# A change to a kernel

A Trainium2 kernel in Tile for eight cores. Each change is traced through the code before it is run; then its result is given, and at the end why.

## The inputs

From the reference program:

~~~python
kernel_name = 'mk_sandwich_d1_jaxref_r4_b998a3'
~~~

The reference program's inputs, by name, type and shape, before any split over the cores:

~~~text
L0_attn_x: bfloat16 [2, 2048, 256]
L0_attn_in_proj_W: bfloat16 [2048, 256]
L0_attn_in_proj_b: bfloat16 [2048]
L0_attn_conv_w: bfloat16 [512, 4]
L0_attn_conv_b: bfloat16 [512]
L0_attn_dyn_W: bfloat16 [96, 512]
L0_attn_dyn_b: bfloat16 [96]
L0_attn_dt_c: bfloat16 [32]
L0_attn_selB_W: bfloat16 [64, 512]
L0_attn_selC_W: bfloat16 [64, 512]
L0_attn_seldt_W: bfloat16 [32, 512]
L0_attn_beta_W: bfloat16 [32, 512]
L0_attn_beta_b: bfloat16 [32]
L0_attn_rg_W: bfloat16 [32, 512]
L0_attn_rg_b: bfloat16 [32]
L0_attn_ug_W: bfloat16 [32, 512]
L0_attn_ug_b: bfloat16 [32]
L0_attn_Q_W: bfloat16 [1024, 512]
L0_attn_out_W: bfloat16 [256, 512]
L0_attn_D: bfloat16 [512]
L0_attn_rms_w: bfloat16 [256]
L0_attn_gn_w: bfloat16 [512]
L0_attn_gn_b: bfloat16 [512]
L0_ffn_Wr: bfloat16 [256, 8]
L0_ffn_W1: bfloat16 [8, 256, 1024]
L0_ffn_b1: bfloat16 [8, 1024]
L0_ffn_W2: bfloat16 [8, 1024, 256]
L0_ffn_b2: bfloat16 [8, 256]
~~~

## The kernel

This version passes the check below.

~~~python
import numpy as np
import concourse.bass as bass
import concourse.tile as tile
from concourse import mybir
F32 = mybir.dt.float32
BF = mybir.dt.bfloat16
U32 = mybir.dt.uint32
AF = mybir.ActivationFunctionType
OP = mybir.AluOpType
AX = mybir.AxisListType
P = 128
H = 32
GROUPS = [list(range(8))]
def input_shard_spec():
    return {}
def _bitrev7(i):
    return int(format(i, "07b")[::-1], 2)
def _tables():
    ident = np.eye(P, dtype=np.float32)
    perm = np.zeros((P, P), np.float32)
    for i in range(P):
        perm[i, _bitrev7(i)] = 1.0
    gavg = np.zeros((P, P), np.float32)
    for i in range(P):
        for j in range(P):
            if i // 4 == j // 4:
                gavg[i, j] = 1.0 / 16.0
    import ml_dtypes
    constb = np.concatenate([ident, perm, -ident], axis=1).astype(ml_dtypes.bfloat16)
    h = np.arange(H, dtype=np.float32)
    rope = (np.float32(1.0) / np.power(np.float32(10000.0), h / np.float32(H))).astype(np.float32)
    per = np.zeros((8, P, 240), np.float32)
    for core in range(8):
        q, b = core % 4, core // 4
        t = (q * 512 + np.arange(512, dtype=np.float32)).reshape(P, 4)
        per[core, :, :128] = (t[:, :, None] * rope[None, None, :]).reshape(P, 128)
        per[core, :, 128] = 0.0 if q == 0 else 1.0
        per[core, :, 129 + q] = 1.0
        for r in range(8):
            per[core, :, 133 + r] = 1.0 if r // 4 == b else 0.0
        for r in range(8):
            per[core, :, 144 + r] = 1.0 if r // 4 == b and r % 4 < q else 0.0
        for k in range(3):
            if k >= q:
                per[core, :, 152 + 24 * k:152 + 24 * k + 4] = 1.0
                per[core, :, 152 + 24 * k + 16:152 + 24 * k + 20] = 1.0
    return constb, gavg, per
def kernel(tc, ins, outs):
    nc = tc.nc
    V, S, T, G = nc.vector, nc.scalar, nc.tensor, nc.gpsimd
    out = outs[0]
    A = {k[len("L0_attn_"):]: v for k, v in ins.items() if k.startswith("L0_attn_")}
    Ff = {k[len("L0_ffn_"):]: v for k, v in ins.items() if k.startswith("L0_ffn_")}
    constb_np, const_np, per_np = _tables()
    constb_d = nc.inline_tensor(constb_np, name="constb")
    const_d = nc.inline_tensor(const_np, name="constt")
    per_d = nc.inline_tensor(per_np.reshape(8 * P, 240), name="pert")
    def tt(o, a, b, op, eng=V):
        return eng.tensor_tensor(o, a, b, op)
    def bc(ap, axis, n):
        ap = ap.unsqueeze(axis)
        shp = list(ap.shape)
        shp[axis] = n
        return ap.broadcast_to(shp)
    from contextlib import ExitStack
    with ExitStack() as st:
        one = st.enter_context(tc.sbuf_pool(name="one", bufs=1))
        scr = st.enter_context(tc.sbuf_pool(name="scr", bufs=2))
        scw = st.enter_context(tc.sbuf_pool(name="scw", bufs=4))
        ps = st.enter_context(tc.psum_pool(name="ps", bufs=8))
        def sb(shape, dt, name, pool=one, tag=None):
            return pool.tile(shape, dt, name=name, tag=tag or name)
        def pst(shape, dt, name="psb"):
            return ps.tile(shape, dt, name=name, tag="psb")
        def mm(o, l, r, first, last):
            T.matmul(o, l, r, start=first, stop=last)
        constb = sb([P, 384], BF, "constb")
        nc.scalar.dma_start(out=constb[:], in_=constb_d[:, :])
        wnat = sb([P, 16, 256], BF, "wnat", tag="a8")
        def wload(q, g):
            q.dma_start(out=wnat[:, 4 * g:4 * g + 4, :],
                        in_=A["in_proj_W"][512 * g:512 * g + 512, :].rearrange("(n p) k -> p n k", p=P))
        wload(nc.scalar, 3)
        pid = nc.sync.partition_id()
        eps = sb([P, 2], F32, "eps")
        V.memset(eps[:, 0:1], 1e-11)
        V.memset(eps[:, 1:2], 1e-5)
        warm = sb([1, 1], F32, "warm")
        S.activation(warm[:], eps[0:1, 1:2], AF.Abs_reciprocal_sqrt)
        xf = A["x"].flatten_outer_dims() if hasattr(A["x"], "flatten_outer_dims") else A["x"][:, :, :].flatten_outer_dims()
        xs = sb([P, 4, 256], BF, "xs")
        nc.sync.dma_start(out=xs[:], in_=xf[bass.ds(pid * 512, 512), :].rearrange("(c r) d -> c r d", r=4))
        xh = sb([4, 256], BF, "xh")
        hoff = (pid * 512 + 4092) % 4096
        nc.sync.dma_start(out=xh[:], in_=xf[bass.ds(hoff, 4), :])
        bz = A["in_proj_b"]
        rmsn = sb([2, P], BF, "rmsn")
        parn = sb([P, 6, 4], BF, "parn")
        cwn = sb([P, 4, 4], BF, "cwn")
        bkr = sb([1, 1024], BF, "bkr")
        NS = 352
        brow = sb([1, NS], BF, "brow")
        V.memset(brow[:], 0.0)
        dtrow = sb([1, 32], BF, "dtrow")
        nc.gpsimd.dma_start(out=rmsn[:], in_=A["rms_w"][:].rearrange("(k p) -> k p", p=P))
        nc.gpsimd.dma_start(out=cwn[:], in_=A["conv_w"][:, :].rearrange("(p t) j -> p t j", t=4))
        for n, src in [(5, bz[1536:2048]), (0, A["conv_b"][:])]:
            nc.gpsimd.dma_start(out=parn[:, n, :], in_=src.rearrange("(p t) -> p t", t=4))
        nc.gpsimd.dma_start(out=bkr[:], in_=bz[512:1536].unsqueeze(0))
        nc.gpsimd.dma_start(out=brow[0:1, 0:32], in_=A["dyn_b"][0:32].unsqueeze(0))
        nc.gpsimd.dma_start(out=brow[0:1, 64:96], in_=A["beta_b"][:].unsqueeze(0))
        nc.gpsimd.dma_start(out=brow[0:1, 96:128], in_=A["rg_b"][:].unsqueeze(0))
        nc.gpsimd.dma_start(out=brow[0:1, 128:160], in_=A["ug_b"][:].unsqueeze(0))
        nc.gpsimd.dma_start(out=brow[0:1, 160:224], in_=A["dyn_b"][32:96].unsqueeze(0))
        nc.gpsimd.dma_start(out=dtrow[:], in_=A["dt_c"][:].unsqueeze(0))
        for n, src in [(4, bz[0:512]), (1, A["D"][:]), (2, A["gn_w"][:]), (3, A["gn_b"][:])]:
            nc.gpsimd.dma_start(out=parn[:, n, :], in_=src.rearrange("(p t) -> p t", t=4))
        wload(nc.sync, 1)
        wload(nc.sync, 2)
        per = sb([P, 240], F32, "per")
        nc.sync.dma_start(out=per[:], in_=per_d[bass.ds(pid * P, P), :])
        snat = sb([P, 3, 512], BF, "snat", tag="e4")
        row = 0
        for w, lo, hi in [("dyn_W", 0, 32), ("seldt_W", 0, 32), ("beta_W", 0, 32), ("rg_W", 0, 32),
                          ("ug_W", 0, 32), ("dyn_W", 32, 96), ("selB_W", 0, 32), ("selB_W", 32, 64), ("selC_W", 0, 64)]:
            n, o = row // 128, row % 128
            nc.sync.dma_start(out=snat[o:o + hi - lo, n, :], in_=A[w][lo:hi, :])
            row += hi - lo
        wload(nc.sync, 0)
        qnat = sb([P, 8, 512], BF, "qnat", tag="b8")
        for g in range(2):
            nc.sync.dma_start(out=qnat[:, 4 * g:4 * g + 4, :],
                              in_=A["Q_W"][512 * g:512 * g + 512, :].rearrange("(n p) k -> p n k", p=P))
        onat = sb([P, 2, 512], BF, "onat", tag="g2")
        nc.sync.dma_start(out=onat[:], in_=A["out_W"][:, :].rearrange("(n p) k -> p n k", p=P))
        gavg_t = sb([P, 128], F32, "gavg")
        nc.sync.dma_start(out=gavg_t[:], in_=const_d[:, :])
        gavg = gavg_t[:]
        wr = sb([P, 2, 8], BF, "wr")
        nc.sync.dma_start(out=wr[:], in_=Ff["Wr"][:, :].rearrange("(k p) e -> p k e", p=P))
        b1n = sb([64, 128], BF, "b1n")
        nc.sync.dma_start(out=b1n[:], in_=Ff["b1"][:, :].rearrange("e (f p) -> (e f) p", p=P))
        ident = constb[:, 0:128]
        perm = constb[:, 128:256]
        nident = constb[:, 256:384]
        ones_r = sb([1, P], BF, "ones_r")
        V.memset(ones_r[:], 1.0)
        ones_c = sb([P, 1], BF, "ones_c")
        V.memset(ones_c[:], 1.0)
        par = sb([P, 6, 4], F32, "par")
        PIX = {"cb": 0, "D": 1, "gw": 2, "gb": 3, "bz": 4, "bv": 5}
        rmsp = sb([P, 2], F32, "rmsp")
        def pc(nm, k):
            return par[:, PIX[nm], k:k + 1]
        WT = sb([P, 2, 4, 512], BF, "WT", tag="WT8")
        def wgroup(g, engs):
            for kk in range(2):
                p1 = pst([P, 4, 128], BF)
                for n in range(4):
                    T.transpose(p1[:, n, :], wnat[:, g + n, kk * 128:(kk + 1) * 128], ident)
                if g in (0, 12):
                    gi = 0 if g == 0 else 3
                    engs[kk](WT[:, kk, gi, :].rearrange("p (t q) -> p q t", t=4),
                             p1[:].rearrange("p n (q t) -> p (n q) t", t=4))
                else:
                    h0 = 16 if g == 8 else 0
                    for i in range(2):
                        engs[kk](WT[:, kk, 1 + i, :].rearrange("p (d h) -> p h d", h=H)[:, h0:h0 + 16, :],
                                 p1[:].rearrange("p n (h d i) -> p i (n h) d", h=4, i=2)[:, i, :, :])
        p1 = pst([P, 2], BF)
        T.transpose(p1[:], rmsn[:], ident[0:2, 0:2])
        S.copy(rmsp[:], p1[:])
        pw = pst([P, 384], F32)
        for _ in range(3):
            mm(pw[:], ident, constb[:], True, True)
        wgroup(12, (S.copy, S.copy))
        pw = pst([P, 384], F32)
        for _ in range(4):
            mm(pw[:], ident, constb[:], True, True)
        st6 = sb([P, 4, 6], F32, "st6")
        mv = sb([P, 4, 2], F32, "mv")
        mvh = sb([4, 2], F32, "mvh")
        st6h = sb([4, 6], F32, "st6h")
        rs8 = sb([P, 2, 4], F32, "rs8")
        rsh = sb([4, 1], F32, "rsh")
        xn = sb([P, 4, 256], BF, "xn", tag="h2")
        xnh = sb([4, 256], BF, "xnh")
        for r in range(4):
            V.bn_stats(st6[:, r, :], xs[:, r, :])
            V.bn_aggr(mv[:, r, :], st6[:, r, :])
            S.activation(rs8[:, 0, r:r + 1], mv[:, r, 1:2], AF.Abs_reciprocal_sqrt, bias=eps[:, 0:1], scale=1.0 + 1e-6)
        V.bn_stats(st6h[:], xh[:])
        V.bn_aggr(mvh[:], st6h[:])
        S.activation(rsh[:], mvh[:, 1:2], AF.Abs_reciprocal_sqrt, bias=eps[0:4, 0:1], scale=1.0 + 1e-6)
        for r in range(4):
            V.tensor_scalar(xn[:, r, :], xs[:, r, :], mv[:, r, 0:1], rs8[:, 0, r:r + 1], OP.subtract, OP.mult)
        V.tensor_scalar(xnh[:], xh[:], mvh[:, 0:1], rsh[:], OP.subtract, OP.mult)
        S.activation(rs8[:, 1, :], mv[:, :, 1], AF.Abs_reciprocal_sqrt, bias=eps[:, 1:2])
        wgroup(4, (S.copy, S.copy))
        pw = pst([P, 384], F32)
        for _ in range(3):
            mm(pw[:], ident, constb[:], True, True)
        xnT = sb([P, 2, 512], BF, "xnT")
        for kk in range(2):
            p1 = pst([P, 512], BF)
            for r in range(4):
                T.transpose(p1[:, r * 128:(r + 1) * 128], xn[:, r, kk * 128:(kk + 1) * 128], ident)
            if kk == 0:
                S.activation(xnT[:, kk, :], p1[:], AF.Copy, scale=rmsp[:, kk:kk + 1])
            else:
                V.tensor_scalar(xnT[:, kk, :], p1[:], rmsp[:, kk:kk + 1], None, OP.mult)
        xhT = sb([P, 2, 4], BF, "xhT")
        p1 = pst([P, 2, 4], BF)
        for kk in range(2):
            T.transpose(p1[:, kk, :], xnh[:, kk * 128:(kk + 1) * 128], ident[0:4, 0:4])
        for kk in range(2):
            V.tensor_scalar(xhT[:, kk, :], p1[:, kk, :], rmsp[:, kk:kk + 1], None, OP.mult)
        cw = sb([P, 4, 4], F32, "cw")
        V.tensor_copy(cw[:], cwn[:])
        V.tensor_copy(par[:, 5], parn[:, 5])
        V.tensor_copy(par[:, 0], parn[:, 0])
        diag = sb([P, 4, 4, P], BF, "diag", tag="d4")
        for t in range(4):
            for j in range(4):
                V.tensor_scalar(diag[:, j, t, :], ident, cw[:, t, j:j + 1], None, OP.mult)
        Vp = sb([P, 4, 7, 130], BF, "Vp", tag="v4")
        p2 = pst([P, 4, 4], F32)
        for t in range(4):
            for kk in range(2):
                mm(p2[:, t, :], WT[:, kk, 3, t * 128:(t + 1) * 128], xhT[:, kk, :], kk == 0, kk == 1)
        for t in range(4):
            V.tensor_scalar(Vp[:, t, 3:7, 0], p2[:, t, :], pc("bv", t), per[:, 128:129], OP.add, OP.mult)
        uT = sb([P, 4, 512], BF, "uT")
        for t in range(4):
            p1 = pst([P, 512], F32)
            for kk in range(2):
                mm(p1[:], WT[:, kk, 3, t * 128:(t + 1) * 128], xnT[:, kk, :], kk == 0, kk == 1)
            pv = p1[:].rearrange("p (r c) -> p r c", r=4)
            if t % 2 == 0:
                S.activation(Vp[:, t, 3:7, 1:129], pv, AF.Identity, bias=pc("bv", t))
            else:
                V.tensor_scalar(Vp[:, t, 3:7, 1:129], pv, pc("bv", t), None, OP.add)
            V.tensor_copy(Vp[:, t, 0:3, 1:129], Vp[:, t, 4:7, 0:128])
        wgroup(8, (S.copy, S.copy))
        sT = sb([P, 4, NS], BF, "sT")
        for n, rows in ((0, 128), (1, 128), (2, 96)):
            p1 = pst([P, 4, 128], BF)
            for t in range(4):
                T.transpose(p1[:, t, 0:rows], snat[0:rows, n, t:512:4], ident[0:rows, 0:rows])
            S.copy(sT[:, :, n * 128:n * 128 + rows], p1[:, :, 0:rows])
        wgroup(0, (V.tensor_copy, V.tensor_copy))
        Kt = sb([P, 2, 4, 512], BF, "Kt", tag="a8")
        def kproj(r):
            for i in range(2):
                p1 = pst([P, 512], F32)
                for kk in range(2):
                    mm(p1[:], xnT[:, kk, r * 128:(r + 1) * 128], WT[:, kk, 1 + i, :], kk == 0, False)
                mm(p1[:].rearrange("p (d h) -> p d h", h=H), ones_r[:],
                   bkr[:].rearrange("o (h d i) -> o i d h", h=H, i=2)[:, i], False, True)
                S.copy(Kt[:, i, r, :], p1[:])
        kproj(0)
        for t in range(4):
            p1 = pst([P, 4, 128], F32)
            for j in range(4):
                mm(p1[:], diag[:, j, t, :], Vp[:, t, j:j + 4, 1:129], j == 0, j == 3)
            S.activation(uT[:, t, :], p1[:].rearrange("p r c -> p (r c)"), AF.Silu, bias=pc("cb", t))
        pdt = pst([P, H], F32)
        mm(pdt[:], ones_r[:], dtrow[:], True, True)
        dtc = sb([P, H], F32, "dtc")
        hp = sb([P, 4, NS], F32, "hp")
        hps = [pst([P, NS], F32) for _ in range(4)]
        for r in range(4):
            mm(hps[r][:], ones_r[:], brow[:], True, False)
        for t in range(4):
            for r in range(4):
                mm(hps[r][:], uT[:, t, r * 128:(r + 1) * 128], sT[:, t, :], False, t == 3)
        asp = sb([P, 4, 64], F32, "asp")
        gts = sb([P, 4, 96], F32, "gts")
        S.activation(dtc[:], pdt[:], AF.Softplus)
        for r in range(4):
            S.activation(asp[:, r, :], hps[r][:, 0:64], AF.Softplus)
            V.tensor_copy(hp[:, r, :], hps[r][:])
        S.activation(gts[:], hp[:, :, 64:160], AF.Tanh, scale=0.5)
        for r in range(1, 4):
            kproj(r)
        ut = sb([P, 4, 512], BF, "ut", tag="u4")
        for r in range(4):
            p1 = pst([P, 512], BF)
            for t in range(4):
                T.transpose(p1[:, t * 128:(t + 1) * 128], uT[:, t, r * 128:(r + 1) * 128], ident)
            S.copy(ut[:, r, :].rearrange("p (a t h) -> p h a t", t=4, h=H), p1[:].rearrange("p (t h a) -> p h a t", t=4, h=H))
        big = sb([P, 16384], BF, "big", tag="big")
        S5 = big[:, 0:6144].rearrange("p (s r c) -> p s r c", s=3, r=4)
        YY = big[:, 6144:12288].rearrange("p (q i j c) -> p q i j c", q=2, i=2, j=3)
        L128 = big[:, 12288:15360].rearrange("p (i j c) -> p i j c", i=2, j=3)
        sa1 = big[:, 15360:16384].rearrange("p (i c) -> p i c", i=2)
        def hs(name, tag=None):
            return sb([P, 4, H], F32, "h_" + name, tag="h_" + (tag or name))
        def hcol(o):
            return hp[:, :, o:o + 32]
        V.tensor_scalar(gts[:], gts[:], 0.5, 0.5, OP.mult, OP.add)
        alpha, sdt = asp[:, :, 0:32], asp[:, :, 32:64]
        beta, rg, ug = gts[:, :, 0:32], gts[:, :, 32:64], gts[:, :, 64:96]
        sB = hp[:, :, 224:288].rearrange("p r (h i) -> p r i h", i=2)
        sC = hp[:, :, 288:352].rearrange("p r (h i) -> p r i h", i=2)
        gcf = sb([P, 4, 12, H], BF, "gcf")
        om = hs("om")
        tt(om[:], hcol(160), hcol(192), OP.add)
        tt(om[:], om[:], per[:, 0:128].rearrange("p (r h) -> p r h", r=4), OP.add)
        den = hs("den")
        V.scalar_tensor_tensor(den[:], om[:], -1.0, om[:], OP.mult, OP.max)
        V.scalar_tensor_tensor(den[:], den[:], 1e-4, alpha, OP.add, OP.add)
        dt = hs("dt")
        V.reciprocal(den[:], den[:])
        tt(dt[:], den[:], bc(dtc[:], 1, 4), OP.mult)
        tt(dt[:], dt[:], sdt, OP.add)
        aa = hs("aa")
        ww = hs("ww")
        V.scalar_tensor_tensor(aa[:], dt[:], 0.5, alpha, OP.mult, OP.mult)
        V.scalar_tensor_tensor(ww[:], dt[:], 0.5, om[:], OP.mult, OP.mult)
        w2 = hs("w2")
        tt(w2[:], ww[:], ww[:], OP.mult)
        a1 = hs("a1")
        V.tensor_scalar(a1[:], aa[:], 1.0, None, OP.add)
        tt(a1[:], a1[:], a1[:], OP.mult)
        det = hs("det")
        tt(det[:], a1[:], w2[:], OP.add)
        V.reciprocal(det[:], det[:])
        a2 = hs("a2")
        tt(a2[:], aa[:], aa[:], OP.mult)
        sm = hs("sm")
        tt(sm[:], a2[:], w2[:], OP.add)
        a11 = hs("a11")
        V.tensor_scalar(a11[:], sm[:], -1.0, 1.0, OP.mult, OP.add)
        tt(a11[:], a11[:], det[:], OP.mult)
        a12 = hs("a12")
        V.scalar_tensor_tensor(a12[:], ww[:], 2.0, det[:], OP.mult, OP.mult)
        lam = hs("lam")
        V.tensor_scalar(lam[:], aa[:], -1.0, 1.0, OP.mult, OP.add)
        tt(lam[:], lam[:], lam[:], OP.mult)
        tt(lam[:], lam[:], w2[:], OP.add)
        V.scalar_tensor_tensor(lam[:], lam[:], 1e-19, det[:], OP.max, OP.mult)
        lnl = hs("lnl", "a1")
        S.activation(lnl[:], lam[:], AF.Ln)
        b0 = hs("b0")
        b1_ = hs("b1")
        b00, b01, b11 = hs("b00"), hs("b01"), hs("b11")
        tt(b0[:], beta, sB[:, :, 0, :], OP.mult, G)
        tt(b1_[:], beta, sB[:, :, 1, :], OP.mult, G)
        tt(b01[:], b0[:], sB[:, :, 1, :], OP.mult, G)
        tt(b00[:], b0[:], sB[:, :, 0, :], OP.mult, G)
        tt(b11[:], b1_[:], sB[:, :, 1, :], OP.mult, G)
        for idx, (x, y) in [(3, (b01, a12)), (2, (b01, a11)), (0, (b00, a11)), (5, (b11, a11)), (1, (b00, a12)), (4, (b11, a12))]:
            tt(gcf[:, :, idx, :], x[:], y[:], OP.mult)
        G.tensor_copy(gcf[:, :, 8, :], a11[:])
        G.tensor_copy(gcf[:, :, 9, :], a12[:])
        tt(S5[:, 1], Kt[:, 0], Kt[:, 1], OP.mult)
        tt(S5[:, 0], Kt[:, 0], Kt[:, 0], OP.mult)
        tt(S5[:, 2], Kt[:, 1], Kt[:, 1], OP.mult, G)
        for i in range(2):
            tt(Kt[:, i], Kt[:, i], ut[:], OP.mult, G)
        vp = hs("vp", "a2")
        vq = hs("vq", "sm")
        tt(vp[:], lnl[:], rg, OP.mult)
        S.activation(vp[:], vp[:], AF.Exp)
        V.tensor_scalar(vp[:], vp[:], -1.0, 1.0, OP.mult, OP.add)
        V.tensor_scalar(vp[:], vp[:], 1e-6, None, OP.max)
        S.activation(vq[:], vp[:], AF.Abs_reciprocal_sqrt)
        gv = hs("gv", "lam")
        gb = hs("gb", "den")
        tt(gb[:], beta, ug, OP.mult, G)
        tt(gv[:], vp[:], vq[:], OP.mult)
        tt(gv[:], gv[:], gb[:], OP.mult)
        tt(gcf[:, :, 6, :], gv[:], sB[:, :, 0, :], OP.mult)
        tt(gcf[:, :, 7, :], gv[:], sB[:, :, 1, :], OP.mult)
        def cf(i):
            return bc(gcf[:, :, i, :], 2, 16)
        def v4(ap):
            return ap.rearrange("p r (d h) -> p r d h", h=H)
        X = sb([P, 2, 3, 4, 512], BF, "X", tag="s24")
        def leaf(s, c):
            t = scw.tile([P, 4, 512], BF, name="lf", tag="wk")
            tt(v4(t[:]), v4(S5[:, s]), cf(c), OP.mult)
            return t
        def msum(i, j, terms):
            for r in range(4):
                p1 = pst([P, 512], F32)
                for n, (l, x) in enumerate(terms):
                    rhs = bc(gcf[:, r, x, :], 1, 16) if isinstance(x, int) else x[:, r, :].rearrange("p (d h) -> p d h", h=H)
                    mm(p1[:].rearrange("p (d h) -> p d h", h=H), l, rhs, n == 0, n == len(terms) - 1)
                S.copy(X[:, i, j, r, :], p1[:])
        t3 = leaf(1, 3)
        t0 = leaf(0, 0)
        msum(0, 0, [(ident, 8), (ident, t3), (nident, t0)])
        t5 = leaf(2, 5)
        msum(1, 1, [(ident, 8), (nident, t3), (nident, t5)])
        t2 = leaf(1, 2)
        t1 = leaf(0, 1)
        msum(0, 1, [(ident, 9), (nident, t2), (nident, t1)])
        t4 = leaf(2, 4)
        msum(1, 0, [(ident, t4), (nident, t2), (nident, 9)])
        for i in range(2):
            tt(v4(X[:, i, 2]), v4(Kt[:, i]), cf(6 + i), OP.mult)
        cfq = sb([P, 2, 4, 512], BF, "cfq", tag="a8")
        for i in range(2):
            for r in range(4):
                G.tensor_copy(cfq[:, i, r, :].rearrange("p (h d) -> p h d", h=H), bc(sC[:, r, i, :], 2, 16))
        def cprod(x2, x1):
            ta = scw.tile([P, 2, 3, 512], BF, name="ca", tag="wk")
            tb = scw.tile([P, 2, 3, 512], BF, name="cb", tag="wk")
            tt(ta[:], bc(x2[:, :, 0, :], 2, 3), bc(x1[:, 0, :, :], 1, 2), OP.mult)
            tt(tb[:], bc(x2[:, :, 1, :], 2, 3), bc(x1[:, 1, :, :], 1, 2), OP.mult)
            return ta, tb
        Y1 = [YY[:, 0], YY[:, 1]]
        for p in range(2):
            x2 = X[:, :, :, 2 * p + 1, :]
            ta, tb = cprod(x2, X[:, :, :, 2 * p, :])
            for i in range(2):
                for j in range(3):
                    p1 = pst([P, 512], F32)
                    mm(p1[:], ident, ta[:, i, j, :], True, False)
                    mm(p1[:], ident, tb[:, i, j, :], False, j < 2)
                    if j == 2:
                        mm(p1[:], ident, x2[:, i, 2, :], False, True)
                    (V.tensor_copy if p == 1 and i == 1 else S.copy)(Y1[p][:, i, j, :], p1[:])
        Ls = {128: L128}
        ta, tb = cprod(Y1[1], Y1[0])
        for i in range(2):
            for j in range(3):
                p1 = pst([P, 4, 128], F32)
                for t in range(4):
                    sl = slice(t * 128, (t + 1) * 128)
                    mm(p1[:, t, :], ta[:, i, j, sl], perm, True, False)
                    mm(p1[:, t, :], tb[:, i, j, sl], perm, False, j < 2)
                    if j == 2:
                        mm(p1[:, t, :], Y1[1][:, i, 2, sl], perm, False, True)
                (S.copy if (i + j) % 2 == 0 else V.tensor_copy)(Ls[128][:, i, j, :].rearrange("p (c t) -> p t c", t=4), p1[:])
        def combine(dst, x2, x1, n, dt):
            ta = scr.tile([P, 2, 3, n], dt, name="ca", tag="cl")
            tb = scr.tile([P, 2, 3, n], dt, name="cb", tag="cl")
            tt(ta[:], bc(x2[:, :, 0, :], 2, 3), bc(x1[:, 0, :, :], 1, 2), OP.mult)
            tt(tb[:], bc(x2[:, :, 1, :], 2, 3), bc(x1[:, 1, :, :], 1, 2), OP.mult)
            tt(ta[:, :, 2, :], ta[:, :, 2, :], x2[:, :, 2, :], OP.add)
            tt(dst, ta[:], tb[:], OP.add)
        n = 128
        while n > 1:
            m = n // 2
            dtp = BF if m > 16 else F32
            Ls[m] = sb([P, 2, 3, 4 * m], dtp, "L%d" % m)
            combine(Ls[m][:], Ls[n][:, :, :, 4 * m:8 * m], Ls[n][:, :, :, 0:4 * m], 4 * m, dtp)
            n = m
        every = sb([P, 8, 24], F32, "every")
        with tc.collective(replica_groups=GROUPS, shared_outs=[every[:]], sems=1) as cc:
            (recv,) = cc.sems
            cc.remote_dma_broadcast_einops(every[:], Ls[1][:].rearrange("p a b c -> p (a b c)"), remote_sem=recv, repeat="R p f -> S p R f")
            cc.wait_inc(recv, 16, acquire=[every[:]])
        QT = sb([P, 4, 2, 512], BF, "QT", tag="QT8")
        for t in range(4):
            for hf in range(2):
                p1 = pst([P, 4, 128], BF)
                for n in range(4):
                    T.transpose(p1[:, n, :], qnat[:, 4 * hf + n, t:512:4], ident)
                S.copy(QT[:, t, :, 256 * hf:256 * hf + 256].rearrange("p i (n q) -> p i n q", n=4),
                       p1[:].rearrange("p n (q i) -> p i n q", i=2))
        V.tensor_copy(par[:, 1:5], parn[:, 1:5])
        qt = sb([P, 2, 4, 512], BF, "qt", tag="b8")
        for r in range(4):
            for i in range(2):
                p1 = pst([P, 512], F32)
                for t in range(4):
                    mm(p1[:], uT[:, t, r * 128:(r + 1) * 128], QT[:, t, i, :], t == 0, t == 3)
                S.copy(qt[:, i, r, :], p1[:])
        zs = sb([P, 4, 512], BF, "zs")
        for t in range(4):
            p1 = pst([P, 512], F32)
            for kk in range(2):
                mm(p1[:], WT[:, kk, 0, t * 128:(t + 1) * 128], xnT[:, kk, :], kk == 0, kk == 1)
            S.activation(zs[:, t, :], p1[:], AF.Silu, bias=pc("bz", t))
        OWT = sb([P, 4, 256], BF, "OWT")
        for hf in range(2):
            p1 = pst([P, 4, 128], BF)
            for t in range(4):
                T.transpose(p1[:, t, :], onat[:, hf, t:512:4], ident)
            S.copy(OWT[:, :, hf * 128:(hf + 1) * 128], p1[:])
        Du = sb([P, 4, 512], BF, "Du", tag="d4")
        for t in range(4):
            G.tensor_scalar(Du[:, t, :], uT[:, t, :], pc("D", t), None, OP.mult)
        atp = sb([P, 4, 256], F32, "atp", tag="hp")
        for r in range(4):
            p1 = pst([P, 256], F32)
            for t in range(4):
                mm(p1[:], Du[:, t, r * 128:(r + 1) * 128], OWT[:, t, :], t == 0, t == 3)
            V.scalar_tensor_tensor(atp[:, r, :], xs[:, r, :], rs8[:, 1, r:r + 1], p1[:], OP.mult, OP.add)
        for i in range(2):
            tt(qt[:, i], qt[:, i], cfq[:, i], OP.mult)
        eve = sb([P, 8, 24], F32, "eve")
        own = sb([P, 3, 24], F32, "own")
        tt(eve[:], every[:], bc(per[:, 144:152], 2, 24), OP.mult)
        tt(own[:], eve[:, 0:3], eve[:, 4:7], OP.add)
        tt(own[:], own[:], per[:, 152:224].rearrange("p (q f) -> p q f", q=3), OP.add)
        ow = own[:].rearrange("p q (i j t) -> p q i j t", i=2, j=3)
        def apply_small(dst, M, s, nn):
            pr = scr.tile([P, 3, 2, nn], F32, name="pr", tag="pr")
            V.tensor_copy(pr[:, 2], M[:, :, 2, :])
            tt(pr[:, 0:2], M[:, :, 0:2, :].rearrange("p i j n -> p j i n"), bc(s, 2, 2), OP.mult)
            with nc.allow_low_precision(reason="three-term sum rounded once"):
                V.tensor_reduce(dst, pr[:].rearrange("p k i n -> p i n k"), AX.X, OP.add)
        pre = sb([P, 2, 2, 4], F32, "pre")
        apply_small(pre[:, 0], ow[:, 1], ow[:, 0, :, 2, :], 4)
        apply_small(pre[:, 1], ow[:, 2], pre[:, 0], 4)
        St = sb([P, 2, 512], BF, "St")
        V.tensor_copy(St[:, :, 0:4], pre[:, 1])
        n = 1
        def apply(dst, M, s, nn, dt):
            ta = scr.tile([P, 2, nn], dt, name="aa", tag="cl")
            tb = scr.tile([P, 2, nn], dt, name="ab", tag="cl")
            tt(ta[:], M[:, :, 0, :], bc(s[:, 0, :], 1, 2), OP.mult)
            tt(tb[:], M[:, :, 1, :], bc(s[:, 1, :], 1, 2), OP.mult)
            tt(ta[:], ta[:], M[:, :, 2, :], OP.add)
            tt(dst, ta[:], tb[:], OP.add)
        while n < 128:
            if n <= 8:
                apply_small(St[:, :, 4 * n:8 * n], Ls[2 * n][:, :, :, 0:4 * n], St[:, :, 0:4 * n], 4 * n)
            else:
                apply(St[:, :, 4 * n:8 * n], Ls[2 * n][:, :, :, 0:4 * n], St[:, :, 0:4 * n], 4 * n, BF)
            n *= 2
        ss = sb([P, 2, 512], BF, "ss", tag="h2")
        for i in range(2):
            p1 = pst([P, 512], BF)
            for t in range(4):
                T.transpose(p1[:, t * 128:(t + 1) * 128], St[:, i, :].rearrange("p (c t) -> p t c", t=4)[:, t, :], perm)
            (S.copy if i == 0 else V.tensor_copy)(ss[:, i, :], p1[:])
        sn = sb([P, 4, 2, 512], BF, "sn", tag="QT8")
        yp = {}
        def app(r, M, s):
            ta = scw.tile([P, 2, 512], BF, name="aa", tag="wk")
            tb = scw.tile([P, 2, 512], BF, name="ab", tag="wk")
            tt(ta[:], M[:, :, 0, :], bc(s[:, 0, :], 1, 2), OP.mult)
            tt(tb[:], M[:, :, 1, :], bc(s[:, 1, :], 1, 2), OP.mult)
            for i in range(2):
                p1 = pst([P, 512], F32)
                mm(p1[:], ident, M[:, i, 2, :], True, False)
                mm(p1[:], ident, ta[:, i, :], False, False)
                mm(p1[:], ident, tb[:, i, :], False, True)
                if r == 1:
                    S.copy(sa1[:, i, :], p1[:])
                S.copy(sn[:, r, i, :].rearrange("p (h d) -> p d h", h=H), p1[:].rearrange("p (d h) -> p d h", h=H))
        def yprod(r):
            y = scw.tile([P, 2, 512], BF, name="yp", tag="wk")
            tt(y[:], qt[:, :, r, :], sn[:, r], OP.mult)
            yp[r] = y
        app(1, Y1[0], ss)
        app(0, X[:, :, :, 0, :], ss)
        app(3, Y1[1], sa1)
        app(2, X[:, :, :, 2, :], sa1)
        for r in (1, 0, 3, 2):
            yprod(r)
        yT = sb([P, 4, 512], BF, "yT", tag="v4")
        gst = sb([P, 4, 6], F32, "gst")
        yps = [pst([P, 512], F32) for _ in range(4)]
        for r in (1, 0, 3, 2):
            for t in range(4):
                for i in range(2):
                    mm(yps[t][:, r * 128:(r + 1) * 128], yp[r][:, i, t:512:4], ident, i == 0, i == 1)
        for t in range(4):
            V.bn_stats(gst[:, t, :], yps[t][:])
            S.copy(yT[:, t, :], yps[t][:])
        gmv = sb([P, 2], F32, "gmv")
        V.bn_aggr(gmv[:], gst[:].rearrange("p a b -> p (a b)"))
        gs = sb([P, 2], F32, "gs")
        V.tensor_copy(gs[:, 0:1], gmv[:, 0:1])
        V.scalar_tensor_tensor(gs[:, 1:2], gmv[:, 0:1], gmv[:, 0:1], gmv[:, 1:2], OP.mult, OP.add)
        every2 = sb([P, 8, 2], F32, "every2")
        with tc.collective(replica_groups=GROUPS, shared_outs=[every2[:]], sems=1) as cc:
            (recv,) = cc.sems
            cc.remote_dma_broadcast_einops(every2[:], gs[:], remote_sem=recv, repeat="R p f -> S p R f")
            cc.wait_inc(recv, 16, acquire=[every2[:]])
        ev2 = sb([P, 8, 2], F32, "ev2")
        tt(ev2[:], every2[:], bc(per[:, 133:141], 2, 2), OP.mult)
        W1a = sb([P, 8, 2, 1024], BF, "W1a", tag="big")
        V.tensor_scalar(W1a[0:1, :, 0, 0], ev2[0:1, :, 0], 0.0, None, OP.mult)
        for e in range(8):
            nc.sync.dma_start(out=W1a[:, e], in_=Ff["W1"][e, :, :].rearrange("(k p) f -> p k f", p=P))
        pg = pst([P, 16], F32)
        mm(pg[:], gavg, ev2[:].rearrange("p a b -> p (a b)"), True, True)
        gm = sb([P, 2], F32, "gm")
        V.tensor_reduce(gm[:], pg[:].rearrange("p (a b) -> p b a", b=2), AX.X, OP.add)
        gvr = sb([P, 2], F32, "gvr")
        tt(gvr[:, 0:1], gm[:, 0:1], gm[:, 0:1], OP.mult)
        tt(gvr[:, 1:2], gm[:, 1:2], gvr[:, 0:1], OP.subtract)
        gr = sb([P, 1], F32, "gr")
        S.activation(gr[:], gvr[:, 1:2], AF.Abs_reciprocal_sqrt, bias=eps[:, 1:2])
        gsc = sb([P, 2, 4], F32, "gsc")
        V.tensor_scalar(gsc[:, 0, :], par[:, 2, :], gr[:], None, OP.mult)
        V.tensor_scalar(gsc[:, 1, :], gsc[:, 0, :], gm[:, 0:1], -1.0, OP.mult, OP.mult)
        tt(gsc[:, 1, :], gsc[:, 1, :], par[:, 3, :], OP.add)
        gT = sb([P, 4, 512], BF, "gT", tag="u4")
        for t in (0, 1, 2, 3):
            g1 = scr.tile([P, 512], BF, name="g1", tag="cl")
            if t % 2 == 1:
                S.activation(g1[:], yT[:, t, :], AF.Identity, scale=gsc[:, 0, t:t + 1], bias=gsc[:, 1, t:t + 1])
            else:
                V.tensor_scalar(g1[:], yT[:, t, :], gsc[:, 0, t:t + 1], gsc[:, 1, t:t + 1], OP.mult, OP.add)
            tt(gT[:, t, :], g1[:], zs[:, t, :], OP.mult)
        x2 = sb([P, 4, 256], F32, "x2", tag="e4")
        xl2 = sb([P, 4, 256], BF, "xl2", tag="g2")
        def ln_stats(src, tagn):
            s6 = scr.tile([P, 6], F32, name="s6", tag="s6" + tagn)
            m2 = scr.tile([P, 2], F32, name="m2", tag="m2" + tagn)
            V.bn_stats(s6[:], src)
            V.bn_aggr(m2[:], s6[:])
            rr = scr.tile([P, 1], F32, name="rr", tag="rr" + tagn)
            S.activation(rr[:], m2[:, 1:2], AF.Abs_reciprocal_sqrt, bias=eps[:, 1:2])
            return m2, rr
        ops_ = [pst([P, 256], F32) for _ in range(4)]
        for t in range(4):
            for r in range(4):
                mm(ops_[r][:], gT[:, t, r * 128:(r + 1) * 128], OWT[:, t, :], t == 0, t == 3)
        ats = [atp[:, r, :] for r in range(4)]
        def ln_coef(src, tagn):
            m2, rr = ln_stats(src, tagn)
            nb = scr.tile([P, 1], F32, name="nb", tag="nb" + tagn)
            V.scalar_tensor_tensor(nb[:], m2[:, 0:1], -1.0, rr[:], OP.mult, OP.mult)
            return rr, nb
        for r in range(4):
            tt(ats[r], ops_[r][:], atp[:, r, :], OP.add)
            rr, nb = ln_coef(ats[r], "a%d" % r)
            S.activation(ats[r], ats[r], AF.Identity, scale=rr[:], bias=nb[:])
            tt(x2[:, r, :], ats[r], xs[:, r, :], OP.add, G)
            rr, nb = ln_coef(x2[:, r, :], "b%d" % r)
            S.activation(xl2[:, r, :], x2[:, r, :], AF.Identity, scale=rr[:], bias=nb[:])
        wrf = sb([P, 2, 8], F32, "wrf")
        V.tensor_copy(wrf[:], wr[:])
        pq = pst([P, 2], F32)
        for kk in range(2):
            for r in range(4):
                mm(pq[:, kk:kk + 1], xl2[:, r, kk * 128:(kk + 1) * 128], ones_c[:], r == 0, r == 3)
        pool_s = sb([P, 2], F32, "pool_s")
        V.tensor_scalar(pool_s[:], pq[:], 1.0 / 2048.0, None, OP.mult)
        pl = pst([P, 8], F32)
        for kk in range(2):
            mm(pl[:], pool_s[:, kk:kk + 1].broadcast_to([P, P]), wrf[:, kk, :], kk == 0, kk == 1)
        lg = sb([P, 8], F32, "lg")
        V.tensor_copy(lg[:], pl[:])
        every3 = sb([P, 8, 8], F32, "every3")
        with tc.collective(replica_groups=GROUPS, shared_outs=[every3[:]], sems=1) as cc:
            (recv,) = cc.sems
            cc.remote_dma_broadcast_einops(every3[:], lg[:], remote_sem=recv, repeat="R p f -> S p R f")
            cc.wait_inc(recv, 16, acquire=[every3[:]])
        xT = sb([P, 2, 512], BF, "xT2", tag="h2")
        for kk in range(2):
            p1 = pst([P, 512], BF)
            for r in range(4):
                T.transpose(p1[:, r * 128:(r + 1) * 128], xl2[:, r, kk * 128:(kk + 1) * 128], ident)
            S.copy(xT[:, kk, :], p1[:])
        b2n = sb([1, 2, 256], BF, "b2n")
        b1T = sb([P, 8, 8], F32, "b1T")
        p1 = pst([P, 64], BF)
        T.transpose(p1[:], b1n[:], ident[0:64, 0:64])
        S.copy(b1T[:].rearrange("p a b -> p (a b)"), p1[:])
        ev3 = sb([P, 8, 8], F32, "ev3")
        tt(ev3[:], every3[:], bc(per[:, 133:141], 2, 8), OP.mult)
        lgt = sb([P, 8], F32, "lgt")
        V.tensor_reduce(lgt[:], ev3[:].rearrange("p r e -> p e r"), AX.X, OP.add)
        mx = sb([P, 8], F32, "mx")
        mi = sb([P, 8], U32, "mi")
        V.max(mx[:], lgt[:])
        V.max_index(mi[:], mx[:], lgt[:])
        dlt = sb([P, 1], F32, "dlt")
        tt(dlt[:], mx[:, 0:1], mx[:, 1:2], OP.subtract)
        wk = sb([P, 2], F32, "wkk")
        S.activation(dlt[:], dlt[:], AF.Tanh, scale=0.5)
        V.tensor_scalar(wk[:, 0:1], dlt[:], 0.5, 0.5, OP.mult, OP.add)
        V.tensor_scalar(wk[:, 1:2], dlt[:], -0.5, 0.5, OP.mult, OP.add)
        W1s = sb([P, 2, 2, 1024], BF, "W1s", tag="a8")
        W2s = sb([P, 2, 8, 256], BF, "W2s", tag="WT8")
        b1s = sb([P, 2, 8], F32, "b1s")
        b2s = sb([1, 256], BF, "b2s")
        b2f = sb([1, 2, 256], F32, "b2f")
        ev = [V.value_load(mi[0:1, k:k + 1], min_val=0, max_val=7) for k in range(2)]
        es = [nc.sync.value_load(mi[0:1, k:k + 1], min_val=0, max_val=7) for k in range(2)]
        W2r = []
        for k in range(2):
            V.tensor_copy(W1s[:, k], W1a[:, bass.ds(ev[k], 1)].rearrange("p o k f -> p (o k) f"))
            V.tensor_copy(b1s[:, k], b1T[:, bass.ds(ev[k], 1), :].rearrange("p o f -> p (o f)"))
            w = scw.tile([P, 8, 256], BF, name="W2r", tag="wk")
            nc.sync.dma_start(out=w[:], in_=Ff["W2"][bass.ds(es[k], 1), :, :].rearrange("o (f p) d -> p (o f) d", p=P))
            nc.sync.dma_start(out=b2n[:, k, :], in_=Ff["b2"][bass.ds(es[k], 1), :])
            W2r.append(w)
        for k in range(2):
            V.tensor_scalar(W2s[:, k], W2r[k][:], wk[:, k:k + 1], None, OP.mult)
            V.tensor_scalar(b2f[:, k], b2n[:, k, :], wk[0:1, k:k + 1], None, OP.mult)
        tt(b2s[:], b2f[:, 0], b2f[:, 1], OP.add)
        hT = sb([P, 2, 8, 512], BF, "hT", tag="s24")
        for k in range(2):
            for f in range(8):
                p1 = pst([P, 512], F32)
                for kk in range(2):
                    mm(p1[:], W1s[:, k, kk, f * 128:(f + 1) * 128], xT[:, kk, :], kk == 0, kk == 1)
                S.activation(hT[:, k, f, :], p1[:], AF.Gelu, bias=b1s[:, k, f:f + 1])
        ob = sb([P, 4, 256], BF, "ob", tag="sT")
        eo = [sb([P, 8, 256], BF, "eo%d" % r, tag=tg) for r, tg in enumerate(("u4", "v4", "zs", "b8"))]
        of = out[:, :, :].flatten_outer_dims().rearrange("(R c r) d -> c R r d", R=8, r=4)
        with tc.collective(replica_groups=GROUPS, shared_outs=[e[:] for e in eo], sems=4) as cc:
            for r in range(4):
                p1 = pst([P, 256], F32)
                for k in range(2):
                    for f in range(8):
                        mm(p1[:], hT[:, k, f, r * 128:(r + 1) * 128], W2s[:, k, f, :], k == 0 and f == 0, False)
                mm(p1[:], ones_r[:], b2s[:], False, True)
                m2, rr = ln_stats(p1[:], "c%d" % r)
                at = ats[r]
                V.tensor_scalar(at, p1[:], m2[:, 0:1], rr[:], OP.subtract, OP.mult)
                tt(ob[:, r, :], at, x2[:, r, :], OP.add)
                cc.remote_dma_broadcast_einops(eo[r][:], ob[:, r, :], remote_sem=cc.sems[r], repeat="R p f -> S p R f")
                if r:
                    cc.wait_inc(cc.sems[r - 1], 16, acquire=[eo[r - 1][:]])
            cc.wait_inc(cc.sems[3], 16, acquire=[eo[3][:]])
        for r in range(4):
            (nc.sync if r % 2 == 0 else nc.scalar).dma_start(out=of[:, :, r, :], in_=eo[r][:])
~~~

## The check

Each version is built for the chip and then run in the instruction-level simulator with its race detector on. The run must end, and the outputs must be finite and agree with the reference within bounds. A version can fail by a data race, a semaphore race, a deadlock, NaN or inf, wrong values, a read of memory that it has not written, or a refusal by the build. The simulator fills memory that was never written with NaN and refuses most reads of bytes that still belong to an earlier tile. Tile gives a tile its slot at its first write; tiles of one tag take their slots in the order in which the code first writes them, while other ready work may be reordered; a deadlock over slots is found when the kernel is built.

## Change 1, to the kernel above

~~~diff
--- before.py
+++ after.py
@@ -67,11 +67,12 @@
         one = st.enter_context(tc.sbuf_pool(name="one", bufs=1))
         scr = st.enter_context(tc.sbuf_pool(name="scr", bufs=2))
         scw = st.enter_context(tc.sbuf_pool(name="scw", bufs=4))
-        ps = st.enter_context(tc.psum_pool(name="ps", bufs=8))
+        pst_ = st.enter_context(ExitStack())
+        ps = [pst_.enter_context(tc.psum_pool(name="ps", bufs=8))]
         def sb(shape, dt, name, pool=one, tag=None):
             return pool.tile(shape, dt, name=name, tag=tag or name)
         def pst(shape, dt, name="psb"):
-            return ps.tile(shape, dt, name=name, tag="psb")
+            return ps[0].tile(shape, dt, name=name, tag="psb")
         def mm(o, l, r, first, last):
             T.matmul(o, l, r, start=first, stop=last)
         constb = sb([P, 384], BF, "constb")
@@ -82,6 +83,8 @@
                         in_=A["in_proj_W"][512 * g:512 * g + 512, :].rearrange("(n p) k -> p n k", p=P))
         wload(nc.scalar, 3)
         pid = nc.sync.partition_id()
+        ecn = sb([P, 1], F32, "ecn")
+        V.memset(ecn[:], float(np.e))
         eps = sb([P, 2], F32, "eps")
         V.memset(eps[:, 0:1], 1e-11)
         V.memset(eps[:, 1:2], 1e-5)
@@ -485,12 +488,14 @@
         Du = sb([P, 4, 512], BF, "Du", tag="d4")
         for t in range(4):
             G.tensor_scalar(Du[:, t, :], uT[:, t, :], pc("D", t), None, OP.mult)
-        atp = sb([P, 4, 256], F32, "atp", tag="hp")
-        for r in range(4):
-            p1 = pst([P, 256], F32)
-            for t in range(4):
-                mm(p1[:], Du[:, t, r * 128:(r + 1) * 128], OWT[:, t, :], t == 0, t == 3)
-            V.scalar_tensor_tensor(atp[:, r, :], xs[:, r, :], rs8[:, 1, r:r + 1], p1[:], OP.mult, OP.add)
+        rsb = sb([P, 2, 4], BF, "rsb")
+        rsl = sb([P, 4], F32, "rsl")
+        G.tensor_copy(rsb[:, 0], rs8[:, 1])
+        tt(rsl[:], rs8[:, 1], rsb[:, 0], OP.subtract, G)
+        dgx = sb([P, 2, 4, P], BF, "dgx", tag="hp")
+        for r in range(4):
+            G.tensor_scalar(dgx[:, 0, r, :], ident, rs8[:, 1, r:r + 1], None, OP.mult)
+            G.tensor_scalar(dgx[:, 1, r, :], ident, rsl[:, r:r + 1], None, OP.mult)
         for i in range(2):
             tt(qt[:, i], qt[:, i], cfq[:, i], OP.mult)
         eve = sb([P, 8, 24], F32, "eve")
@@ -565,6 +570,13 @@
         for t in range(4):
             V.bn_stats(gst[:, t, :], yps[t][:])
             S.copy(yT[:, t, :], yps[t][:])
+        oacc = [pst([P, 2, 256], F32) for _ in range(2)]
+        ops_ = [oacc[r // 2][:, r % 2, :] for r in range(4)]
+        for r in range(4):
+            for n in range(2):
+                mm(ops_[r], dgx[:, n, r, :], xs[:, r, :], n == 0, False)
+            for t in range(4):
+                mm(ops_[r], Du[:, t, r * 128:(r + 1) * 128], OWT[:, t, :], False, False)
         gmv = sb([P, 2], F32, "gmv")
         V.bn_aggr(gmv[:], gst[:].rearrange("p a b -> p (a b)"))
         gs = sb([P, 2], F32, "gs")
@@ -596,7 +608,7 @@
         tt(gsc[:, 1, :], gsc[:, 1, :], par[:, 3, :], OP.add)
         gT = sb([P, 4, 512], BF, "gT", tag="u4")
         for t in (0, 1, 2, 3):
-            g1 = scr.tile([P, 512], BF, name="g1", tag="cl")
+            g1 = scw.tile([P, 512], BF, name="g1", tag="wk")
             if t % 2 == 1:
                 S.activation(g1[:], yT[:, t, :], AF.Identity, scale=gsc[:, 0, t:t + 1], bias=gsc[:, 1, t:t + 1])
             else:
@@ -612,23 +624,30 @@
             rr = scr.tile([P, 1], F32, name="rr", tag="rr" + tagn)
             S.activation(rr[:], m2[:, 1:2], AF.Abs_reciprocal_sqrt, bias=eps[:, 1:2])
             return m2, rr
-        ops_ = [pst([P, 256], F32) for _ in range(4)]
         for t in range(4):
             for r in range(4):
-                mm(ops_[r][:], gT[:, t, r * 128:(r + 1) * 128], OWT[:, t, :], t == 0, t == 3)
-        ats = [atp[:, r, :] for r in range(4)]
+                mm(ops_[r], gT[:, t, r * 128:(r + 1) * 128], OWT[:, t, :], False, t == 3)
         def ln_coef(src, tagn):
             m2, rr = ln_stats(src, tagn)
             nb = scr.tile([P, 1], F32, name="nb", tag="nb" + tagn)
             V.scalar_tensor_tensor(nb[:], m2[:, 0:1], -1.0, rr[:], OP.mult, OP.mult)
             return rr, nb
-        for r in range(4):
-            tt(ats[r], ops_[r][:], atp[:, r, :], OP.add)
-            rr, nb = ln_coef(ats[r], "a%d" % r)
-            S.activation(ats[r], ats[r], AF.Identity, scale=rr[:], bias=nb[:])
-            tt(x2[:, r, :], ats[r], xs[:, r, :], OP.add, G)
+        off = sb([P, 4], F32, "off")
+        def lna(r):
+            m2, rr = ln_stats(ops_[r], "a%d" % r)
+            V.scalar_tensor_tensor(x2[:, r, :], ops_[r], rr[:], xs[:, r, :], OP.mult, OP.add)
+            tt(off[:, r:r + 1], m2[:, 0:1], rr[:], OP.mult, G)
+        def lnb(r):
             rr, nb = ln_coef(x2[:, r, :], "b%d" % r)
             S.activation(xl2[:, r, :], x2[:, r, :], AF.Identity, scale=rr[:], bias=nb[:])
+        lna(0)
+        lna(1)
+        lnb(0)
+        lna(2)
+        lnb(1)
+        lna(3)
+        lnb(2)
+        lnb(3)
         wrf = sb([P, 2, 8], F32, "wrf")
         V.tensor_copy(wrf[:], wr[:])
         pq = pst([P, 2], F32)
@@ -667,22 +686,25 @@
         V.max(mx[:], lgt[:])
         V.max_index(mi[:], mx[:], lgt[:])
         dlt = sb([P, 1], F32, "dlt")
-        tt(dlt[:], mx[:, 0:1], mx[:, 1:2], OP.subtract)
+        tt(dlt[:], mx[:, 1:2], mx[:, 0:1], OP.subtract, G)
         wk = sb([P, 2], F32, "wkk")
-        S.activation(dlt[:], dlt[:], AF.Tanh, scale=0.5)
-        V.tensor_scalar(wk[:, 0:1], dlt[:], 0.5, 0.5, OP.mult, OP.add)
-        V.tensor_scalar(wk[:, 1:2], dlt[:], -0.5, 0.5, OP.mult, OP.add)
+        tt(dlt[:], ecn[:], dlt[:], OP.pow, G)
+        G.tensor_scalar(wk[:, 0:1], dlt[:], 1.0, None, OP.add)
+        V.reciprocal(wk[:, 0:1], wk[:, 0:1])
+        tt(wk[:, 1:2], dlt[:], wk[:, 0:1], OP.mult, G)
         W1s = sb([P, 2, 2, 1024], BF, "W1s", tag="a8")
         W2s = sb([P, 2, 8, 256], BF, "W2s", tag="WT8")
         b1s = sb([P, 2, 8], F32, "b1s")
         b2s = sb([1, 256], BF, "b2s")
         b2f = sb([1, 2, 256], F32, "b2f")
-        ev = [V.value_load(mi[0:1, k:k + 1], min_val=0, max_val=7) for k in range(2)]
         es = [nc.sync.value_load(mi[0:1, k:k + 1], min_val=0, max_val=7) for k in range(2)]
         W2r = []
         for k in range(2):
-            V.tensor_copy(W1s[:, k], W1a[:, bass.ds(ev[k], 1)].rearrange("p o k f -> p (o k) f"))
-            V.tensor_copy(b1s[:, k], b1T[:, bass.ds(ev[k], 1), :].rearrange("p o f -> p (o f)"))
+            ev = V.value_load(mi[0:1, k:k + 1], min_val=0, max_val=7)
+            for lo, hi in ((0, 256), (256, 1024)) if k == 0 else ((0, 1024),):
+                V.tensor_copy(W1s[:, k, :, lo:hi], W1a[:, bass.ds(ev, 1), :, lo:hi].rearrange("p o k f -> p (o k) f"))
+                if lo == 0:
+                    V.tensor_copy(b1s[:, k], b1T[:, bass.ds(ev, 1), :].rearrange("p o f -> p (o f)"))
             w = scw.tile([P, 8, 256], BF, name="W2r", tag="wk")
             nc.sync.dma_start(out=w[:], in_=Ff["W2"][bass.ds(es[k], 1), :, :].rearrange("o (f p) d -> p (o f) d", p=P))
             nc.sync.dma_start(out=b2n[:, k, :], in_=Ff["b2"][bass.ds(es[k], 1), :])
@@ -692,26 +714,44 @@
             V.tensor_scalar(b2f[:, k], b2n[:, k, :], wk[0:1, k:k + 1], None, OP.mult)
         tt(b2s[:], b2f[:, 0], b2f[:, 1], OP.add)
         hT = sb([P, 2, 8, 512], BF, "hT", tag="s24")
-        for k in range(2):
-            for f in range(8):
-                p1 = pst([P, 512], F32)
-                for kk in range(2):
-                    mm(p1[:], W1s[:, k, kk, f * 128:(f + 1) * 128], xT[:, kk, :], kk == 0, kk == 1)
-                S.activation(hT[:, k, f, :], p1[:], AF.Gelu, bias=b1s[:, k, f:f + 1])
+        pst_.close()
+        ps[0] = st.enter_context(tc.psum_pool(name="ps2", bufs=5))
+        pacc = st.enter_context(tc.psum_pool(name="pacc", bufs=1))
+        f2 = [pacc.tile([P, 2, 256], F32, name="f2%d" % n, tag="f2%d" % n) for n in range(2)]
+        yo = [f2[r // 2][:, r % 2, :] for r in range(4)]
+        done = [0, 0, 0, 0]
+        def second(r, upto):
+            while done[r] < upto:
+                k, f = divmod(done[r], 8)
+                mm(yo[r], hT[:, k, f, r * 128:(r + 1) * 128], W2s[:, k, f, :], False, done[r] == 15)
+                done[r] += 1
+        for s in range(16):
+            k, f = divmod(s, 8)
+            p1 = pst([P, 512], F32)
+            for kk in range(2):
+                mm(p1[:], W1s[:, k, kk, f * 128:(f + 1) * 128], xT[:, kk, :], kk == 0, kk == 1)
+            S.activation(hT[:, k, f, :], p1[:], AF.Gelu, bias=b1s[:, k, f:f + 1])
+            if s == 9:
+                for r in range(4):
+                    mm(yo[r], ones_r[:], b2s[:], True, False)
+            if s >= 9:
+                n = 3
+                for r in range(4):
+                    while n and done[r] < s - 1:
+                        second(r, done[r] + 1)
+                        n -= 1
         ob = sb([P, 4, 256], BF, "ob", tag="sT")
         eo = [sb([P, 8, 256], BF, "eo%d" % r, tag=tg) for r, tg in enumerate(("u4", "v4", "zs", "b8"))]
         of = out[:, :, :].flatten_outer_dims().rearrange("(R c r) d -> c R r d", R=8, r=4)
         with tc.collective(replica_groups=GROUPS, shared_outs=[e[:] for e in eo], sems=4) as cc:
             for r in range(4):
-                p1 = pst([P, 256], F32)
-                for k in range(2):
-                    for f in range(8):
-                        mm(p1[:], hT[:, k, f, r * 128:(r + 1) * 128], W2s[:, k, f, :], k == 0 and f == 0, False)
-                mm(p1[:], ones_r[:], b2s[:], False, True)
-                m2, rr = ln_stats(p1[:], "c%d" % r)
-                at = ats[r]
-                V.tensor_scalar(at, p1[:], m2[:, 0:1], rr[:], OP.subtract, OP.mult)
-                tt(ob[:, r, :], at, x2[:, r, :], OP.add)
+                second(r, 16)
+                m2, rr = ln_stats(yo[r], "c%d" % r)
+                nb = scr.tile([P, 1], F32, name="nb", tag="nbc%d" % r)
+                V.scalar_tensor_tensor(nb[:], m2[:, 0:1], rr[:], off[:, r:r + 1], OP.mult, OP.add)
+                at = scr.tile([P, 256], F32, name="at", tag="at")
+                V.tensor_scalar(at[:], yo[r], rr[:], nb[:], OP.mult, OP.subtract)
+                tt(ob[:, r, :], at[:], x2[:, r, :], OP.add)
                 cc.remote_dma_broadcast_einops(eo[r][:], ob[:, r, :], remote_sem=cc.sems[r], repeat="R p f -> S p R f")
                 if r:
                     cc.wait_inc(cc.sems[r - 1], 16, acquire=[eo[r - 1][:]])
~~~

### Trace

1. The diff, hunk by hunk.
 - PSUM pool `ps` (8 bufs) moves into its own `ExitStack` `pst_`; `pst` goes through `ps[0]`.
 - New `ecn` [P,1], memset to e.
 - `atp` leaves; `rsb`, `rsl` and `dgx` (tag `hp`, bf16, 2 KiB per partition) arrive, all made on GpSimd.
 - After the `yps` evacuation: `oacc`, two tiles [P,2,256] F32; `ops_[r]` is half of `oacc[r // 2]`; diagonal and `Du` matmuls go into it.
 - `g1` moves from tag `cl` to `wk`.
 - The `gT` matmuls use start False; `lna`/`lnb` replace the layernorm loop, with `off`.
 - Router weights by `pow` on GpSimd.
 - The expert copy is split, with the register load inside the loop.
 - `pst_` closes; `ps2` (5 bufs) and `pacc` (two tiles `f20`, `f21`) open; second-layer matmuls interleave with the first.
 - The output layernorm uses `nb`, `off` and scratch `at`.

2. Pool change. `ps` took 8 slots of one bank each. At `pst_.close()` every earlier PSUM tile has its last reader already written in the code: `xT` and `b1T` are evacuated, and `pq`, `pl`, `oacc` are read. Afterwards 5 + 2 = 7 banks of 8 are asked for. No space question remains.

3. PSUM slots around the long-lived tiles. Four `yps`, then two `oacc`, then `pg` and `pq` make eight live at most; `pl` needs a ninth, and the `yps` are read by `bn_stats` and `S.copy`. No later tile is needed for those reads, so no cycle forms.

4. `hp` tag. Slot size stays [P,4,352] F32 = 5632 bytes; `dgx` is 2*4*128*2 = 2048. The old tile's last readers are the `cfq` copies of `sC` and earlier coefficient work, all ahead of the first `dgx` write. The slot frees normally.

5. `dgx` operands. `ident`, `rs8[:, 1]` and `rsl` are SBUF, so GpSimd may use them; the Trainium skill's PSUM page forbids that engine only PSUM. `rsb[:, 0]` is written before `rsl` reads it; `rsb[:, 1]` is never read. High plus low bf16 parts restore the scale of `xs`. Bytes are all written.

6. `wk` order: four `yp` tiles, four `g1`, two `W2r`, in four slots. `yp` ends with the `yps` matmuls, which precede every `g1`; each `g1` is read once, by the `gT` product. Each slot frees without needing a later tile.

7. The `oacc` bank. Its size is 2*256*4 = 2048 bytes, exactly one bank, with `ops_[0]` on columns 0-255 and `ops_[1]` on 256-511, all 128 partitions. The lines are
 `mm(ops_[r], dgx[:, n, r, :], xs[:, r, :], n == 0, False)` and
 `mm(ops_[r], Du[...], OWT[:, t, :], False, False)`.
 Run by hand:
 - r=0, n=0: start clears the bank's bits, writes columns 0-255, sets their bits. n=1 and four `Du` matmuls add. Bits 0-255 set.
 - r=1, n=0: start True again. Question: does this touch columns 0-255? By the Trainium skill's PSUM page a start matmul clears the bits of the whole 2 KiB bank on the quadrants written, data kept. So bits 0-255 become clear, then bits 256-511 are set.
 - r=2, r=3 repeat this in the second bank.

8. What then lands on columns 0-255? `mm(ops_[r], gT[:, t, ...], OWT[:, t, :], False, t == 3)` with t=0, r=0: start False and bits clear, so it overwrites. The sum of scaled `xs` and the `Du` product disappears from `ops_[0]`. Then t=1..3 add. For r=1, bits are set and t=0 adds properly. In the second bank, r=2 is lost and r=3 kept. Had a scheduler swapped the two groups, the other half would be lost instead: both use start, and both are still open when the second starts.

9. Is there a line that restores the lost part? `atp`, which formerly held it in SBUF, is removed. `lna` reads `ops_[r]` and adds `xs` unnormalised, outside the layernorm; nothing re-adds the inner residual or skip term. So `ops_[0]` and `ops_[2]`, from which `x2` and `xl2` for r=0 and r=2 are made, are finite but come from the gated product alone. Half the rows are affected, and the pooled router logits with them.

10. Same pattern in `f2`. At s=9 the loop `mm(yo[r], ones_r[:], b2s[:], True, False)` runs r=0..3. `f20` holds `yo[0]` and `yo[1]`: the second start clears the first's bits. Then `second(0, 1)` at s=9 runs with start False on `yo[0]` and overwrites the bias row; likewise `yo[2]` in `f21`. The bias `b2s` is lost for r=0 and 2, a smaller error. The sums themselves survive, because the starts all precede the first `second`.

11. The interleave. At s=9 the limit is `done[r] < 8`, three matmuls, all for r=0 (f=0..2); s=10 reaches 6; s=11 reaches 9 under limit 10; s=15 allows indices to 13, and `hT` is written through 15. Then `second(r, 16)` finishes. Index never passes a written `hT` slice, and stop falls on 15.

12. Layernorm algebra. `x2` lacks the row constant `off` = mean*rr, which the following layernorm cancels. At the end `at` = yo*rr - (mean*rr + off), and adding `x2` gives the intended sum. Sound.

13. Router weights. `dlt` = second minus first, at most 0; `pow(e, dlt)` lies in (0,1]; `wk0` = 1/(1+p), `wk1` = p*wk0, equal to the old tanh form. `ecn` is memset at the start. The Trainium skill does not say whether GpSimd takes `pow`; the printed lines show nothing against it.

14. Expert copy. Columns 0-256 and 256-1024 cover 1024 for k=0; one pass for k=1; `b1s` is copied once each. VectorE reads of a PSUM bank that TensorE also writes are ordered by Tile per bank. SBUF growth is about 2 KiB (`at`) plus small columns, with the total well short of 208 KiB.

15. Weighing. No space, slot or ordering fault emerged. The certain fault is two open accumulation groups in one bank, both with start: `ops_[0]` and `ops_[2]` lose the residual and skip terms on every schedule, and `yo[0]`, `yo[2]` lose their bias. No NaN arises, as overwritten data is finite. The forecast is finite output that disagrees with the reference.

Verdict before the run: it gives wrong values (chance of passing: 6 in 100).

### Result

The version was refused by the build.

~~~text
ValueError: Not enough space for pool "scw" with 24 kb per partition, max_allocated=0 in MemoryType.SB. There was 23.84375 kb per partition left
Pool allocated at kernel.py:69
~~~

## Trying a fix

The message names `scw`: its tag `wk` wants four slots of 6144 bytes, 24 kb, set by `ca` and `cb`. Only 23.84375 kb is left after `one` and `scr`, so 160 bytes are missing. The change adds two 1024-byte slots for `at`, eight 32-byte slots for `nbc0` to `nbc3`, and about 128 bytes for `ecn`, `rsb`, `rsl` and `off`. Tag `cl` of `scr` has two 3072-byte slots, idle after `apply`, since `g1` moved away; `at` fits there and gives back 2048 bytes.

Steps 7 to 10 also hold: the second start in an `oacc` or `f2` bank clears the first half's bits. One start matmul over each whole bank cures it: zeros for `oacc`, the bias for `f2`. It overlaps both halves, so both stay behind it.

~~~diff
--- before.py
+++ after.py
@@ -573,7 +573,9 @@
         oacc = [pst([P, 2, 256], F32) for _ in range(2)]
         ops_ = [oacc[r // 2][:, r % 2, :] for r in range(4)]
+        for n in range(2):
+            mm(oacc[n][:].rearrange("p a b -> p (a b)"), ones_r[:], ident[0:1, 1:2].broadcast_to([1, 512]), True, False)
         for r in range(4):
             for n in range(2):
-                mm(ops_[r], dgx[:, n, r, :], xs[:, r, :], n == 0, False)
+                mm(ops_[r], dgx[:, n, r, :], xs[:, r, :], False, False)
             for t in range(4):
                 mm(ops_[r], Du[:, t, r * 128:(r + 1) * 128], OWT[:, t, :], False, False)
@@ -733,6 +735,6 @@
             S.activation(hT[:, k, f, :], p1[:], AF.Gelu, bias=b1s[:, k, f:f + 1])
             if s == 9:
-                for r in range(4):
-                    mm(yo[r], ones_r[:], b2s[:], True, False)
+                for n in range(2):
+                    mm(f2[n][:], ones_r[:], bc(b2s[:], 1, 2), True, False)
             if s >= 9:
                 n = 3
@@ -750,5 +752,5 @@
                 nb = scr.tile([P, 1], F32, name="nb", tag="nbc%d" % r)
                 V.scalar_tensor_tensor(nb[:], m2[:, 0:1], rr[:], off[:, r:r + 1], OP.mult, OP.add)
-                at = scr.tile([P, 256], F32, name="at", tag="at")
+                at = scr.tile([P, 256], F32, name="at", tag="cl")
                 V.tensor_scalar(at[:], yo[r], rr[:], nb[:], OP.mult, OP.subtract)
                 tt(ob[:, r, :], at[:], x2[:, r, :], OP.add)
~~~

Returning 2048 bytes against 160 missing leaves 1888 spare, and no `cl` tile follows the `at` tiles, so two slots suffice. Each accumulation bank now has one start, over all 512 columns, and every later matmul adds. The zero operand is `ident[0, 1]`. Risks remain in `pow` on GpSimd, closing and reopening the PSUM pools, and the stride-zero operand. These weigh less than the two cured faults. Chance of passing: 77 in 100.

The patched version stopped with an error in the simulator.

~~~text
concourse.bass_interp.WorkerFailure: Worker process crashed during simulation: 1 (exit code 1), 3 (exit code 1), 4 (exit code 1), 5 (exit code 1), 6 (exit code 1), 7 (exit code 1), 8 (exit code 1)
Worker 1 raised RuntimeError: I-1284: start=False matmul into psb_1193 outside an open accumulation group in that PSUM bank (none started, already stopped, or the data belongs to another group): missing start=True?
(The other workers' errors are in this exception's `raised`, and on stderr.)
~~~

### A second try, on top of the first

The space fault is gone: the build passed, and the group fault behind it, only half cured by the first patch, now shows. The message says that `I-1284`, a start=False matmul into `psb_1193`, met no open group in that bank. `psb_1193` is likely `oacc[0]`. Each `oacc` bank has one opening over both halves, but two stops: at t=3, r=0 stops the group, and r=1 then adds with start False to a stopped group. The second bank does the same with r=2 and r=3.

`f2` holds the same slip: `second(0, 16)` stops at `done[r] == 15` while `yo[1]` has matmuls left. Each bank needs one stop, on its odd r. In `f2` both halves must also be finished before the layernorm reads the even one.

~~~diff
--- before.py
+++ after.py
@@ -629,5 +629,5 @@
         for t in range(4):
             for r in range(4):
-                mm(ops_[r], gT[:, t, r * 128:(r + 1) * 128], OWT[:, t, :], False, t == 3)
+                mm(ops_[r], gT[:, t, r * 128:(r + 1) * 128], OWT[:, t, :], False, t == 3 and r % 2 == 1)
         def ln_coef(src, tagn):
             m2, rr = ln_stats(src, tagn)
@@ -726,5 +726,5 @@
             while done[r] < upto:
                 k, f = divmod(done[r], 8)
-                mm(yo[r], hT[:, k, f, r * 128:(r + 1) * 128], W2s[:, k, f, :], False, done[r] == 15)
+                mm(yo[r], hT[:, k, f, r * 128:(r + 1) * 128], W2s[:, k, f, :], False, done[r] == 15 and r % 2 == 1)
                 done[r] += 1
         for s in range(16):
@@ -748,5 +748,6 @@
         with tc.collective(replica_groups=GROUPS, shared_outs=[e[:] for e in eo], sems=4) as cc:
             for r in range(4):
-                second(r, 16)
+                for q in range(r, r // 2 * 2 + 2):
+                    second(q, 16)
                 m2, rr = ln_stats(yo[r], "c%d" % r)
                 nb = scr.tile([P, 1], F32, name="nb", tag="nbc%d" % r)
~~~

Each of the four banks now has one start over its 512 columns and one stop, on the last matmul written for it. In the loop `done` reaches at most 14, so index 15 of `yo[1]` and `yo[3]` comes after all of `yo[0]` and `yo[2]`. No read comes before a stop. No space is added. What remains is `pow` on GpSimd, the second PSUM pool and the bounds, none of which the stopped run confirmed. Chance of passing: 83 in 100.

The patched version passed the check.

The run confirms the patched version in the simulator; it was not run on a chip. The patch cures both faults; no run tested a hunk alone. `nbc0` to `nbc3` are no growth: the four `nba` tags went. "Each bank needs one stop" is the simulator's rule; a chip ignores stop. "must also be finished" was not tested on its own by any run; hardware allows a synchronised mid-group read.

## Why change 1 failed

Space: a tag reserves `bufs` slots of its largest tile, and every pool must fit the partition; this is Tile's rule. With 32-byte padding the net growth is 2176 bytes: 2048 for `at` and 128 for the four small tiles. The earlier kernel had about 2016 spare. Dropping `atp` frees nothing, because `hp` (5632 bytes) still sizes that slot.

Groups: by the Trainium skill's PSUM page, a start clears the written-bits of the whole bank on the quadrants written, so groups open together on the same bank and quadrants may have at most one start between them, on the first matmul issued there. The simulator further takes a stop as closing the bank's group; on a chip it has no observable effect. The second run's message fits the stop rule, and the passed run, whose patch left one stop per bank, bears it out; that `psb_1193` is `oacc[0]` was inferred. No run reached the two starts.

Before the change, `ops_` was four tiles with a bank each. In `yps`, which shares a bank among slices, each slice's group ended before the next began.

The trace in hindsight. Step 14 went wrong: "SBUF growth is about 2 KiB (`at`) plus small columns, with the total well short of 208 KiB." The growth was roughly right, but the total was assumed and never added. With 32-byte padding the printed shapes give 175872 bytes for `one`, 12544 for `scr` and 24576 for `scw`: 212992, which is 208 KiB exactly. The message implies 160 bytes fewer were available. The sum therefore showed no margin at all, though not the last 160 bytes.

Steps 7 and 10 decide the second fault, and they hold by the PSUM page, but no run had the two starts in a simulated program. The trace did not weigh the stops: with a shared bank, step 11's "stop falls on 15" is one stop per half and so two per bank, which the simulator refuses in the same pattern.

Step 15's "No space ... fault emerged" fell with step 14, and its forecast of finite wrong output fell too, because the build stopped before any value was computed. The patched version's whole-bank opening overlaps both halves, so neither half can run ahead of it.

To carry over. When a change adds a new tag to a multi-buffer pool in a kernel that nearly fills SBUF, add up every pool as `bufs` times the largest tile per tag before calling the growth small. A tile removed from a shared tag frees nothing unless it was the largest there. When two open sums share a PSUM bank on the same quadrants, count the starts there for the bank, not per sum; for the simulator, count the stops in the same way.
